# A change to a kernel

A Trainium2 kernel in Tile for eight cores. Each change is traced through the code before it is run; then its result is given, and at the end why.

## The inputs

From the reference program:

~~~python
kernel_name = 'mk_macaron_d1_jaxref_r4_24a286'
~~~

The reference program's inputs, by name, type and shape, before any split over the cores:

~~~text
L0_attn_x: bfloat16 [2, 2048, 256]
L0_attn_Wq: bfloat16 [256, 256]
L0_attn_bq: bfloat16 [256]
L0_attn_Wk: bfloat16 [256, 256]
L0_attn_bk: bfloat16 [256]
L0_attn_Wv: bfloat16 [256, 256]
L0_attn_bv: bfloat16 [256]
L0_attn_Wo: bfloat16 [256, 256]
L0_attn_bo: bfloat16 [256]
L0_ffn_gate_w: bfloat16 [16, 256]
L0_ffn_Wg: bfloat16 [16, 512, 256]
L0_ffn_Wu: bfloat16 [16, 512, 256]
L0_ffn_Wd: bfloat16 [16, 256, 512]
L0_ffn_Ws_g: bfloat16 [512, 256]
L0_ffn_Ws_u: bfloat16 [512, 256]
L0_ffn_Ws_d: bfloat16 [256, 512]
~~~

## The kernel

This version passes the check below.

~~~python
import numpy as np
import ml_dtypes
import concourse.bass as bass
from concourse import mybir
from concourse.libnrt import (
    PhysicalAddress,
    get_dma_mask_from_physical,
    logical_to_physical_core_id,
)
from concourse.kernels.custom_comms.operand import DstId, remote_transfer
BF = mybir.dt.bfloat16
F32 = mybir.dt.float32
I32 = mybir.dt.int32
U32 = mybir.dt.uint32
U16 = mybir.dt.uint16
A = mybir.AluOpType
ACTF = mybir.ActivationFunctionType
AX = mybir.AxisListType
PSUM = bass.MemoryType.PSUM
P = 128
NT = 16
D = 256
FF = 512
T = 16
ITERS = 6
EPS = 1e-5
G4 = ("core_b", "hbm")
SAFE = 64.0
def input_shard_spec():
    return {
        "L0_attn_x": ("core_a", None, None),
        "L0_attn_Wq": (G4, None),
        "L0_attn_Wk": (G4, None),
        "L0_attn_Wv": (G4, None),
        "L0_attn_bq": (G4,),
        "L0_attn_bk": (G4,),
        "L0_ffn_Wg": (G4, None, None),
        "L0_ffn_Wu": (G4, None, None),
        "L0_ffn_Wd": (G4, None, None),
    }
def _consts():
    f = {}
    b = {}
    p = np.arange(P)
    thr = np.zeros((P, ITERS, T), np.float32)
    for k in range(ITERS):
        thr[:, k, :] = np.arange(T) * (2.0 ** (-4 * (k + 1)))
    f["thr"] = thr.reshape(P, -1)
    f["iota16"] = np.tile(np.arange(16, dtype=np.float32), (P, 1))
    f["pidx"] = p.astype(np.float32)[:, None]
    ob = np.zeros((P, 1), np.float32)
    for h in range(4):
        ob[32 * h + 16 : 32 * h + 19] = 1.0
    f["onesb"] = ob
    f["ident"] = np.eye(P, dtype=np.float32)
    sel = np.zeros((P, P), np.float32)
    for m in range(P):
        sel[32 * (m // 32) + 16, m] = 1.0
    f["sel"] = sel
    mm = np.zeros((P, 16), np.float32)
    mm[p, p % 16] = 1.0
    f["maskm"] = mm
    f["mhalf"] = np.full((P, 16), -0.5, np.float32)
    b["ident"] = np.eye(P)
    b["ut"] = (p[:, None] < p[None, :]).astype(np.float32)
    b["tri"] = (p[:, None] <= p[None, :]).astype(np.float32)
    ms = np.zeros((P, P))
    for h in range(4):
        for i in range(16):
            ms[32 * h + i, 32 * h + i] = 1
            ms[32 * h + 16 + i, 32 * h + i] = 1
    b["msum"] = ms
    pq = np.zeros((P, P))
    for h in range(4):
        for i in range(16):
            pq[16 * h + i, 32 * h + i] = 1
        for i in range(8):
            pq[16 * h + 8 + i, 32 * h + 16 + i] = -1
            pq[16 * h + i, 32 * h + 24 + i] = 1
    b["permq"] = pq
    e = np.zeros((P, 2, P))
    for k in range(2):
        e[8 * k + p // 16, k, p] = 1
    b["spread"] = e.reshape(P, 2 * P)
    lq = np.zeros((P, 32))
    lk = np.zeros((P, 32))
    for h in range(4):
        lq[32 * h : 32 * h + 16, h] = 1
        lk[32 * h : 32 * h + 16, 4 + h] = 1
    b["lq"] = lq
    b["lk"] = lk
    theta = 1.0 / 10000.0 ** (np.arange(0, 16, 2) / 16.0)
    ang = np.arange(1, 2049)[None, :] * theta[:, None]
    ang = np.concatenate([ang, ang], 0)
    rope = np.concatenate([np.cos(ang), np.sin(ang)], 0).astype(np.float32)
    return f, b, rope
def _pack(d, np_dt):
    off, cols, c = {}, [], 0
    for k, v in d.items():
        off[k] = (c, v.shape[1])
        cols.append(v)
        c += v.shape[1]
    return off, np.concatenate(cols, 1).astype(np_dt), c
NODE = 128
SYNC = mybir.DependencyInfo(mybir.DependencyClass.Sync, mybir.DependencyReason.DATA)
def _phys(lg, node_id):
    return logical_to_physical_core_id(lg, node_id, trn_type="TRN2")
def exchange(tc, sends, outs, expect, after=()):
    nc = tc.nc
    with tc.collective(
        replica_groups=[list(range(8))], shared_outs=outs, sems=2
    ) as cc:
        passed = cc.remote_sem_update_broadcast(cc.sems[1]).ins
        same = [_phys(l, 0) for l in range(NODE)] == [_phys(l, 1) for l in range(NODE)]
        for arm in tc.SwitchCoreId([mybir.EngineType.Pool], n=NODE if same else 4 * NODE):
            nid = arm.node_id_4 & 1
            ps = arm.pa.phys
            lg = next(l for l in range(NODE) if _phys(l, nid) == ps)
            me = lg % 8
            taken = 0
            trs = []
            for dst_rank, dst, src, n in sends(me):
                pd = _phys(lg - me + dst_rank, nid)
                free = get_dma_mask_from_physical(ps, pd) & ~taken
                mine = [e for e in range(16) if free >> e & 1][:n]
                assert len(mine) == n, (ps, pd, bin(free))
                m = sum(1 << e for e in mine)
                taken |= m
                pa = PhysicalAddress.from_phys(pd)
                trs.append(
                    remote_transfer(
                        dst_ids=[DstId(rid=pa.rid, pnc=pa.pnc)],
                        dma_engine_mask=m,
                        remote_sem=cc.sems[0].sem,
                        src=src,
                        dst=dst,
                    )
                )
            sent = cc.remote_dma_fused(trs)
            for i in after:
                tc.add_manual_dep(sent.ins, i.name, SYNC, reason="sends what these accumulate")
        cc.wait_inc(cc.sems[0], expect, acquire=outs)
        cc.wait_inc(cc.sems[1], passed.remote_sem_inc(), acquire=outs)
def kernel(tc, ins, outs):
    nc = tc.nc
    V, S, G, PE, SP = nc.vector, nc.scalar, nc.gpsimd, nc.tensor, nc.sync
    x = ins["L0_attn_x"][0]
    out = outs[0][:].rearrange("b t d -> (b t) d")
    fc, bc, rope = _consts()
    foff, fdat, fn = _pack(fc, np.float32)
    boff, bdat, bn = _pack(bc, ml_dtypes.bfloat16)
    fdram = nc.inline_tensor(fdat, name="cst_f")
    bdram = nc.inline_tensor(bdat, name="cst_b")
    rdram = nc.inline_tensor(rope, name="cst_rope")
    pid = SP.partition_id()
    own = SP.snap(pid % 4)
    import contextlib
    es = contextlib.ExitStack()
    with es:
        cst = es.enter_context(tc.tile_pool(name="cst", bufs=1))
        pers = es.enter_context(tc.tile_pool(name="pers", bufs=1))
        x_sb = pers.tile([P, NT, D], BF, name="x_sb", tag="rec")
        xv = x.rearrange("(j p) d -> p j d", p=P)
        SP.dma_start(out=x_sb[:, 0:8], in_=xv[:, 0:8])
        S.dma_start(out=x_sb[:, 8:16], in_=xv[:, 8:16])
        cb = cst.tile([P, bn], BF, name="cb")
        S.dma_start(out=cb[:], in_=bdram[:])
        g_sb = cst.tile([20, D], BF, name="g_sb")
        gw = ins["L0_ffn_gate_w"]
        SP.dma_start(out=g_sb[4:20], in_=gw[:])
        SP.dma_start(out=g_sb[0:4], in_=gw[bass.ds(own * 4, 4), :])
        cf = cst.tile([P, fn], F32, name="cf")
        SP.dma_start(out=cf[:], in_=fdram[:])
        x_own = pers.tile([P, 4, D], BF, name="x_own")
        SP.dma_start(
            out=x_own[:],
            in_=x[bass.ds(own * 512, 512), :].rearrange("(a p) d -> p a d", p=P),
        )
        def F(k):
            o, n = foff[k]
            return cf[:, o : o + n]
        def B(k):
            o, n = boff[k]
            return cb[:, o : o + n]
        ident = B("ident")
        ones = cst.tile([P, P], BF, name="ones")
        V.memset(ones[:], 1.0)
        wT = es.enter_context(tc.tile_pool(name="wT", bufs=1))
        sm = es.enter_context(tc.tile_pool(name="sm", bufs=2))
        work = es.enter_context(tc.tile_pool(name="work", bufs=2))
        wes = contextlib.ExitStack()
        wst = wes.enter_context(tc.tile_pool(name="wst", bufs=2))
        wsg = wst.tile([P, 4, D], BF, name="wsg", bufs=1)
        wsu = wst.tile([P, 4, D], BF, name="wsu", bufs=1)
        wsd = wst.tile([P, 2, FF], BF, name="wsd", bufs=1)
        G.dma_start(out=wsg[:], in_=ins["L0_ffn_Ws_g"][:].rearrange("(f p) d -> p f d", p=P))
        G.dma_start(out=wsu[:], in_=ins["L0_ffn_Ws_u"][:].rearrange("(f p) d -> p f d", p=P))
        G.dma_start(out=wsd[:], in_=ins["L0_ffn_Ws_d"][:].rearrange("(k p) f -> p k f", p=P))
        wge, wue, wde = [], [], []
        for e in range(4):
            a = wst.tile([P, 4, D], BF, name="wg", bufs=2)
            G.dma_start(out=a[:], in_=ins["L0_ffn_Wg"][e].rearrange("(f p) d -> p f d", p=P))
            b_ = wst.tile([P, 4, D], BF, name="wu", bufs=2)
            G.dma_start(out=b_[:], in_=ins["L0_ffn_Wu"][e].rearrange("(f p) d -> p f d", p=P))
            c_ = wst.tile([P, 2, FF], BF, name="wd", bufs=2)
            G.dma_start(out=c_[:], in_=ins["L0_ffn_Wd"][e].rearrange("(k p) f -> p k f", p=P))
            wge.append(a), wue.append(b_), wde.append(c_)
        wq_sb = wst.tile([64, 3, D], BF, name="wq_sb", bufs=1)
        for i, n in enumerate(("Wq", "Wk", "Wv")):
            SP.dma_start(out=wq_sb[:, i], in_=ins["L0_attn_" + n][:])
        bqk = wst.tile([64, 2], BF, name="bqk", bufs=1)
        SP.dma_start(out=bqk[:, 0:1], in_=ins["L0_attn_bq"][:].unsqueeze(1))
        SP.dma_start(out=bqk[:, 1:2], in_=ins["L0_attn_bk"][:].unsqueeze(1))
        bv_sb = wst.tile([P, 2], BF, name="bv_sb", bufs=1)
        SP.dma_start(out=bv_sb[:], in_=ins["L0_attn_bv"][:].rearrange("(k p) -> p k", p=P))
        bo_sb = wst.tile([1, D], BF, name="bo_sb", bufs=1)
        SP.dma_start(out=bo_sb[:], in_=ins["L0_attn_bo"][:].unsqueeze(0))
        wo_nat = wst.tile([P, 2, D], BF, name="wo_nat", bufs=1)
        SP.dma_start(out=wo_nat[:], in_=ins["L0_attn_Wo"][:].rearrange("(k p) i -> p k i", p=P))
        tab = [nc.dram_tensor(f"tab{i}", [2048, 264], U16) for i in range(2)]
        accd = [nc.dram_tensor(f"accd{i}", [2048, D], BF) for i in range(2)]
        zero = cst.tile([P, D], BF, name="zero")
        G.memset(zero[:], 0.0)
        for i in range(2):
            SP.dma_start(
                out=accd[i][:].rearrange("(p j) d -> p j d", p=P), in_=zero[:].unsqueeze(1).to_broadcast([P, NT, D])
            )
        wgT = wT.tile([P, 4, 2, FF], BF, name="wgT")
        wuT = wT.tile([P, 4, 2, FF], BF, name="wuT")
        wdT = wT.tile([P, 4, 4, D], BF, name="wdT")
        wsgT = wT.tile([P, 2, FF], BF, name="wsgT")
        wsuT = wT.tile([P, 2, FF], BF, name="wsuT")
        wsdT = wT.tile([P, 4, D], BF, name="wsdT")
        wqkT = wT.tile([P, 2, 2, P], BF, name="wqkT")
        wvT = wT.tile([P, 2, 64], BF, name="wvT")
        woT = wT.tile([P, 4, D], BF, name="woT")
        bqk_pad = wT.tile([P, 2], F32, name="bqk_pad")
        btot = wT.tile([1, D], BF, name="btot")
        gT = wT.tile([P, 2, 20], BF, name="gT")
        gTf = wT.tile([P, 2, 16], F32, name="gTf")
        gs = wT.tile([P, 20], F32, name="gs")
        def rstd_of(mv, n):
            ve = sm.tile([P, n], F32, name=f"ve{n}")
            G.tensor_scalar(out=ve[:], in0=mv[:, :, 1], scalar1=EPS, scalar2=None, op0=A.add)
            r = sm.tile([P, n], F32, name=f"rstd{n}")
            G.tensor_tensor(out=r[:], in0=ve[:], in1=F("mhalf")[:, :n], op=A.pow)
            return r
        def ln_stats(src, n):
            st = sm.tile([P, n, 6], F32, name=f"st{n}")
            mv = sm.tile([P, n, 2], F32, name=f"mv{n}")
            for j in range(n):
                V.bn_stats(out=st[:, j], in_=src[:, j])
                V.bn_aggr(out=mv[:, j], in_=st[:, j])
            r = rstd_of(mv, n)
            nm = sm.tile([P, n], F32, name=f"nm{n}")
            V.scalar_tensor_tensor(out=nm[:], in0=mv[:, :, 0], scalar=-1.0, in1=r[:], op0=A.mult, op1=A.mult)
            return mv, r, nm
        def transpose_w2(ps, src, dst, eng):
            t = ps.tile([P, 2, FF], BF, tag="tr", bufs=2, name="trt")
            for kd in range(2):
                for f in range(4):
                    PE.transpose(t[:, kd, f * P : f * P + P], src[:, f, kd * P : kd * P + P], ident)
            eng(dst, t[:])
        def transpose_wd(ps, src, dst, eng):
            t = ps.tile([P, 4, D], BF, tag="tr", bufs=2, name="trt")
            for f in range(4):
                for kd in range(2):
                    PE.transpose(t[:, f, kd * P : kd * P + P], src[:, kd, f * P : f * P + P], ident)
            eng(dst, t[:])
        def softmax16(lg, n, width, off):
            mx = sm.tile([P, n], F32, name=f"mx{n}")
            V.tensor_reduce(out=mx[:], in_=lg[:, :, off : off + 16], axis=AX.X, op=A.max)
            V.tensor_tensor(out=lg, in0=lg, in1=mx[:].unsqueeze(2).to_broadcast([P, n, width]), op=A.subtract)
            S.activation(out=lg, in_=lg, func=ACTF.Exp)
            sm_ = sm.tile([P, n], F32, name=f"sum{n}")
            V.tensor_reduce(out=sm_[:], in_=lg[:, :, off : off + 16], axis=AX.X, op=A.add)
            V.reciprocal(out=sm_[:], in_=sm_[:])
            V.tensor_tensor(out=lg, in0=lg, in1=sm_[:].unsqueeze(2).to_broadcast([P, n, width]), op=A.mult)
        def topk(ps, sc):
            thr = sm.tile([P, 4, T], F32, name="thr")
            lo = sm.tile([P, 4], F32, name="lo")
            V.tensor_copy(out=thr[:], in_=F("thr")[:, 0:T].unsqueeze(1).to_broadcast([P, 4, T]))
            for k in range(ITERS):
                cnt = ps.tile([P, 4 * T], F32, tag="e", bufs=2, name="cnt")
                cmp = work.tile([P, NT, 4, T], BF, name="cmp")
                for hf in range(2):
                    js = slice(8 * hf, 8 * hf + 8)
                    V.tensor_tensor(
                        out=cmp[:, js],
                        in0=sc[:, js].unsqueeze(3).to_broadcast([P, 8, 4, T]),
                        in1=thr[:].unsqueeze(1).to_broadcast([P, 8, 4, T]),
                        op=A.is_ge,
                    )
                    for j in range(8 * hf, 8 * hf + 8):
                        PE.matmul(cnt[:], ones[:], cmp[:, j].rearrange("p e t -> p (e t)"), start=(j == 0), stop=(j == NT - 1))
                cand = sm.tile([P, 4, T], F32, name="cand")
                V.scalar_tensor_tensor(
                    out=cand[:], in0=cnt[:].rearrange("p (e t) -> p e t", e=4), scalar=255.5, in1=thr[:],
                    op0=A.is_ge, op1=A.mult,
                )
                lo = sm.tile([P, 4], F32, name="lo")
                V.tensor_reduce(out=lo[:], in_=cand[:], axis=AX.X, op=A.max)
                if k + 1 < ITERS:
                    thr = sm.tile([P, 4, T], F32, name="thr")
                    V.tensor_tensor(
                        out=thr[:],
                        in0=lo[:].unsqueeze(2).to_broadcast([P, 4, T]),
                        in1=F("thr")[:, (k + 1) * T : (k + 2) * T].unsqueeze(1).to_broadcast([P, 4, T]),
                        op=A.add,
                    )
            hi = sm.tile([P, 4], F32, name="hi")
            V.tensor_scalar(out=hi[:], in0=lo[:], scalar1=2.0 ** (-4 * ITERS), scalar2=None, op0=A.add)
            scv = sc.rearrange("p j e -> p e j")
            M = sm.tile([P, 4, 2, NT], BF, name="M")
            ge = sm.tile([P, 4, NT], BF, name="ge")
            V.tensor_tensor(out=M[:, :, 0], in0=scv, in1=hi[:].unsqueeze(2).to_broadcast([P, 4, NT]), op=A.is_ge)
            V.tensor_tensor(out=ge[:], in0=scv, in1=lo[:].unsqueeze(2).to_broadcast([P, 4, NT]), op=A.is_ge)
            V.tensor_tensor(out=M[:, :, 1], in0=ge[:], in1=M[:, :, 0], op=A.subtract)
            mf = M[:].rearrange("p e c j -> p (e c j)")
            cs = ps.tile([P, 2, P], F32, tag="e", bufs=2, name="cs")
            PE.matmul(cs[:, 0], ones[:], mf, start=True, stop=True)
            PE.matmul(cs[:, 1], B("ut"), mf, start=True, stop=True)
            tot = sm.tile([P, P], F32, name="tot")
            V.tensor_copy(out=tot[:], in_=cs[:, 0])
            inc = sm.tile([P, P], F32, name="inc")
            V.tensor_tensor_scan(out=inc[:], data0=tot[:], data1=tot[:], initial=0.0, op0=A.add, op1=A.bypass)
            exc = sm.tile([P, 4, 2 * NT], F32, name="exc")
            ef = exc[:].rearrange("p e c -> p (e c)")
            V.tensor_tensor(out=ef, in0=inc[:], in1=tot[:], op=A.subtract)
            pw = sm.tile([P, 4, 2 * NT], F32, name="pw")
            V.tensor_tensor(out=pw[:], in0=exc[:], in1=exc[:, :, 0:1].to_broadcast([P, 4, 2 * NT]), op=A.subtract)
            pwf = pw[:].rearrange("p e c -> p (e c)")
            V.tensor_tensor(out=pwf, in0=pwf, in1=cs[:, 1], op=A.add)
            V.tensor_tensor(out=pwf, in0=pwf, in1=mf, op=A.mult)
            pos = sm.tile([P, 4, NT], F32, name="pos")
            V.tensor_tensor(out=pos[:], in0=pw[:, :, 0:NT], in1=pw[:, :, NT : 2 * NT], op=A.add)
            V.scalar_tensor_tensor(out=pos[:], in0=ge[:], scalar=-4096.0, in1=pos[:], op0=A.mult, op1=A.add)
            V.tensor_scalar(out=pos[:], in0=pos[:], scalar1=4096.0, scalar2=None, op0=A.add)
            return pos
        def route(ps, pos):
            pf = pos[:].rearrange("p e j -> p (e j)")
            pi = sm.tile([P, 64], I32, name="pi")
            V.tensor_copy(out=pi[:], in_=pf)
            hi = sm.tile([P, 64], I32, name="chi")
            lo = sm.tile([P, 64], I32, name="clo")
            V.tensor_scalar(out=hi[:], in0=pi[:], scalar1=4, scalar2=None, op0=A.logical_shift_right)
            V.tensor_scalar(out=lo[:], in0=pi[:], scalar1=15, scalar2=None, op0=A.bitwise_and)
            io = F("iota16").unsqueeze(1).to_broadcast([P, 64, 16])
            Ah = work.tile([P, 64, 16], BF, name="Ah", bufs=1)
            Bl = work.tile([P, 64, 2, 16], BF, name="Bl", bufs=1)
            V.tensor_tensor(out=Ah[:], in0=hi[:].unsqueeze(2).to_broadcast([P, 64, 16]), in1=io, op=A.is_equal)
            b0 = work.tile([P, 64, 16], BF, name="b0", bufs=1)
            V.tensor_tensor(out=b0[:], in0=lo[:].unsqueeze(2).to_broadcast([P, 64, 16]), in1=io, op=A.is_equal)
            V.tensor_scalar(out=Bl[:, :, 0], in0=b0[:], scalar1=F("pidx"), scalar2=None, op0=A.mult)
            for e in range(4):
                G.tensor_tensor(
                    out=Bl[:, 16 * e : 16 * e + 16, 1], in0=b0[:, 16 * e : 16 * e + 16],
                    in1=F("iota16").unsqueeze(2).to_broadcast([P, 16, 16]), op=A.mult,
                )
            t16 = ps.tile([16, 4, 32], F32, tag="e", bufs=2, name="t16")
            for e in range(4):
                for j in range(NT):
                    c = 16 * e + j
                    PE.matmul(t16[:, e], Ah[:, c], Bl[:, c].rearrange("p a b -> p (a b)"), start=(j == 0), stop=(j == NT - 1))
            t16s = sm.tile([16, 128], BF, name="t16s")
            V.tensor_copy(out=t16s[:], in_=t16[:].rearrange("p a b -> p (a b)"))
            sp = ps.tile([P, 2, 128], F32, tag="e", bufs=2, name="sp")
            so, _ = boff["spread"]
            for k in range(2):
                PE.matmul(sp[:, k], cb[0:16, so + k * P : so + k * P + P], t16s[:], start=True, stop=True)
            pr = sm.tile([P, 16, 16], F32, name="pr")
            V.tensor_tensor(
                out=pr[:], in0=sp[:].rearrange("p k (c b) -> p (k c) b", b=16),
                in1=F("maskm").unsqueeze(1).to_broadcast([P, 16, 16]), op=A.mult,
            )
            rr = sm.tile([P, 8, 2], F32, name="rr")
            V.tensor_reduce(out=rr[:].rearrange("p a b -> p (a b)"), in_=pr[:], axis=AX.X, op=A.add)
            idx = sm.tile([P, 2, 4], I32, name="idx")
            V.scalar_tensor_tensor(
                out=idx[:].rearrange("p k e -> p (k e)"), in0=rr[:, :, 1], scalar=128.0, in1=rr[:, :, 0], op0=A.mult, op1=A.add
            )
            return idx
        def ffn(ps, stage, sc, xoT, base, x2f=None):
            pos = topk(ps, sc)
            idx = route(ps, pos)
            xg = []
            for e in range(4):
                for k in range(2):
                    t = work.tile([P, 264], U16, name="xg", bufs=8)
                    G.indirect_dma_start(
                        out=t[:], out_offset=None, in_=tab[stage][:],
                        in_offset=bass.IndirectOffsetOnAxis(ap=idx[:, k, e : e + 1].bitcast(U32), axis=0),
                    )
                    xg.append(t)
            def glu(xT, wg, wu, n, hname):
                h = work.tile([P, 4, n], BF, name=hname, tag="h", bufs=2)
                step = 512 // n
                for f0 in range(0, 4, step):
                    gp = ps.tile([P, step, n], F32, tag="g", bufs=2, name="gp")
                    up = ps.tile([P, step, n], F32, tag="u", bufs=2, name="up")
                    for w, o in ((wg, gp), (wu, up)):
                        for f in range(step):
                            for kd in range(2):
                                PE.matmul(
                                    o[:, f], w[:, kd, (f0 + f) * P : (f0 + f + 1) * P], xT[:, kd],
                                    start=(kd == 0), stop=(kd == 1),
                                )
                    ga = work.tile([P, step, n], BF, name="ga", bufs=3)
                    S.activation(out=ga[:], in_=gp[:], func=ACTF.Gelu)
                    V.scalar_tensor_tensor(
                        out=h[:, f0 : f0 + step], in0=ga[:], scalar=0.5, in1=up[:], op0=A.mult, op1=A.mult
                    )
                return h
            hs = glu(xoT, wsgT, wsuT, 512, "hs")
            acc = pers.tile([P, 4, D], F32, name="acc")
            for a2 in range(2):
                o = ps.tile([P, 2, D], F32, tag="e", bufs=2, name="so")
                for a in range(2):
                    for f in range(4):
                        PE.matmul(
                            o[:, a], hs[:, f, (2 * a2 + a) * P : (2 * a2 + a + 1) * P], wsdT[:, f],
                            start=(f == 0), stop=(f == 3),
                        )
                V.tensor_tensor(out=acc[:, 2 * a2 : 2 * a2 + 2], in0=o[:], in1=base[:, 2 * a2 : 2 * a2 + 2], op=A.add)
            scat = []
            for e in range(4):
                tp = ps.tile([P, 2, 256], BF, tag="tr", bufs=2, name="tp")
                for kd in range(2):
                    for k in range(2):
                        PE.transpose(tp[:, kd, k * P : k * P + P], xg[2 * e + k][:, kd * P : kd * P + P].bitcast(BF), ident)
                xgT = work.tile([P, 2, 256], BF, name="xgT")
                V.tensor_copy(out=xgT[:], in_=tp[:])
                h = glu(xgT, wgT[:, e], wuT[:, e], 256, "he")
                o = ps.tile([P, 2, D], F32, tag="e", bufs=2, name="eop")
                for k in range(2):
                    for f in range(4):
                        PE.matmul(o[:, k], h[:, f, k * P : k * P + P], wdT[:, e, f], start=(f == 0), stop=(f == 3))
                for k in range(2):
                    w = xg[2 * e + k][:, 256:264].bitcast(F32)[:, e : e + 1]
                    eo = work.tile([P, D], BF, name="eo", bufs=4)
                    S.activation(out=eo[:], in_=o[:, k], func=ACTF.Copy, scale=w)
                    sd = G.indirect_dma_start(
                        out=accd[stage][:], out_offset=bass.IndirectOffsetOnAxis(ap=idx[:, k, e : e + 1].bitcast(U32), axis=0),
                        in_=eo[:], in_offset=None, compute_op=A.add,
                    ).ins
                    if k == 1:
                        tc.declare_no_dep(sd, scat[-1], reason="the two halves of one expert's slots hold different tokens")
                    for o_ in scat[2 * e - 2 : 2 * e] if e else []:
                        tc.add_manual_dep(sd, o_.name, SYNC, reason="accumulates after the previous expert")
                    scat.append(sd)
            rec = pers.tile([P, 4, 4, D], BF, name="rec", tag="rec")
            def sends(me):
                b0 = me - me % 4
                return [
                    (b0 + w, rec[:, me % 4], accd[stage][512 * w : 512 * w + 512, :].rearrange("(a p) d -> p a d", p=P), 4)
                    for w in range(4)
                ]
            exchange(tc, sends, [rec[:]], 16, scat[-2:])
            res = pers.tile([P, 4, D], F32, name="res")
            for a2 in range(2):
                o = ps.tile([P, 2, D], F32, tag="e", bufs=2, name="rs")
                for s in range(4):
                    PE.matmul(
                        o[:].rearrange("p a d -> p (a d)"), ident,
                        rec[:, s, 2 * a2 : 2 * a2 + 2].rearrange("p a d -> p (a d)"),
                        start=(s == 0), stop=(s == 3),
                    )
                V.tensor_tensor(out=res[:, 2 * a2 : 2 * a2 + 2], in0=o[:], in1=acc[:, 2 * a2 : 2 * a2 + 2], op=A.add)
            return res
        with tc.tile_pool(name="ps1", bufs=1, space=PSUM) as ps, tc.tile_pool(name="f1", bufs=1) as f1:
            g0 = ps.tile([P, 2, 20], BF, tag="tr", bufs=2, name="g0")
            for kd in range(2):
                PE.transpose(g0[:, kd], g_sb[:, kd * P : kd * P + P], ident[0:20, 0:20])
            V.tensor_copy(out=gT[:], in_=g0[:])
            V.tensor_copy(out=gTf[:], in_=g0[:, :, 4:20])
            g1 = ps.tile([P, 20], F32, tag="e", bufs=2, name="g1")
            for kd in range(2):
                PE.matmul(g1[:], ones[:], gT[:, kd], start=(kd == 0), stop=(kd == 1))
            V.tensor_copy(out=gs[:], in_=g1[:])
            raw = ps.tile([P, NT, 20], F32, tag="e", bufs=2, name="raw")
            for q in range(4):
                t = ps.tile([P, 2, 512], BF, tag="tr", bufs=2, name="xt")
                for kd in range(2):
                    for j in range(4):
                        PE.transpose(t[:, kd, j * P : j * P + P], x_sb[:, 4 * q + j, kd * P : kd * P + P], ident)
                xT = work.tile([P, 2, 512], BF, name="xT")
                S.copy(out=xT[:], in_=t[:])
                for j in range(4):
                    for kd in range(2):
                        PE.matmul(raw[:, 4 * q + j], xT[:, kd, j * P : j * P + P], gT[:, kd], start=(kd == 0), stop=(kd == 1))
            mv, rs, nm = ln_stats(x_sb, NT)
            lg = f1.tile([P, NT, 20], F32, name="lg")
            V.tensor_tensor(
                out=lg[:], in0=nm[:].unsqueeze(2).to_broadcast([P, NT, 20]),
                in1=gs[:].unsqueeze(1).to_broadcast([P, NT, 20]), op=A.mult,
            )
            lr = f1.tile([P, NT, 20], F32, name="lr")
            V.tensor_tensor(out=lr[:], in0=raw[:], in1=rs[:].unsqueeze(2).to_broadcast([P, NT, 20]), op=A.mult)
            V.tensor_tensor(out=lg[:], in0=lg[:], in1=lr[:], op=A.add)
            softmax16(lg[:], NT, 20, 4)
            tabs = work.tile([P, NT, 264], U16, name="tabs", tag="st", bufs=1)
            V.tensor_copy(out=tabs[:, :, 256:264].bitcast(F32), in_=lg[:, :, 0:4])
            for j in range(NT):
                S.activation(
                    out=tabs[:, j, 0:256].bitcast(BF), in_=x_sb[:, j], func=ACTF.Identity, scale=rs[:, j : j + 1], bias=nm[:, j : j + 1]
                )
            SP.dma_start(out=tab[0][:].rearrange("(j p) c -> p j c", p=P), in_=tabs[:])
            mvo, rso, nmo = ln_stats(x_own, 4)
            xno = f1.tile([P, 4, D], BF, name="xno")
            for a in range(4):
                V.tensor_scalar(
                    out=xno[:, a], in0=x_own[:, a], scalar1=rso[:, a : a + 1], scalar2=nmo[:, a : a + 1], op0=A.mult, op1=A.add
                )
            t = ps.tile([P, 2, 512], BF, tag="tr", bufs=2, name="xt")
            for kd in range(2):
                for a in range(4):
                    PE.transpose(t[:, kd, a * P : a * P + P], xno[:, a, kd * P : kd * P + P], ident)
            xnoT = f1.tile([P, 2, 512], BF, name="xnoT")
            S.copy(out=xnoT[:], in_=t[:])
            sc_copy = lambda o, i: S.copy(out=o, in_=i)
            transpose_w2(ps, wsg, wsgT[:], sc_copy)
            transpose_w2(ps, wsu, wsuT[:], sc_copy)
            transpose_wd(ps, wsd, wsdT[:], sc_copy)
            for e in range(4):
                transpose_w2(ps, wge[e], wgT[:, e], sc_copy)
                transpose_w2(ps, wue[e], wuT[:, e], sc_copy)
                transpose_wd(ps, wde[e], wdT[:, e], sc_copy)
            x1 = ffn(ps, 0, lg[:, :, 0:4], xnoT[:], x_own)
            for i in range(2):
                t = ps.tile([P, 2, P], F32, tag="e", bufs=2, name="wqp")
                for kd in range(2):
                    PE.matmul(t[:, kd], wq_sb[:, i, kd * P : kd * P + P], B("permq")[0:64], start=True, stop=True)
                S.copy(out=wqkT[:, i], in_=t[:])
            t = ps.tile([P, 2, 64], F32, tag="e", bufs=2, name="wvp")
            for kd in range(2):
                PE.matmul(t[:, kd], wq_sb[:, 2, kd * P : kd * P + P], ident[0:64, 0:64], start=True, stop=True)
            S.copy(out=wvT[:], in_=t[:])
            t = ps.tile([P, 2], F32, tag="e", bufs=2, name="bqp")
            PE.matmul(t[:], B("permq")[0:64], bqk[:], start=True, stop=True)
            V.tensor_copy(out=bqk_pad[:], in_=t[:])
            wop = wst.tile([P, 2, 16, 32], BF, name="wop", bufs=1)
            V.memset(wop[:], 0.0)
            V.tensor_copy(out=wop[:, :, :, 0:16], in_=wo_nat[:].rearrange("p k (h i) -> p k h i", i=16))
            for s in range(4):
                t = ps.tile([P, D], BF, tag="tr", bufs=2, name="wot")
                for k in range(2):
                    PE.transpose(t[:, k * P : k * P + P], wop[:, k, 4 * s : 4 * s + 4].rearrange("p h i -> p (h i)"), ident)
                S.copy(out=woT[:, s], in_=t[:])
            wnT = wst.tile([P, 2, D], BF, name="wnT", bufs=1)
            t = ps.tile([P, 2, D], BF, tag="tr", bufs=2, name="wnt")
            for ki in range(2):
                for ko in range(2):
                    PE.transpose(t[:, ki, ko * P : ko * P + P], wo_nat[:, ko, ki * P : ki * P + P], ident)
            S.copy(out=wnT[:], in_=t[:])
            t = ps.tile([1, D], F32, tag="e", bufs=2, name="btp")
            for ki in range(2):
                PE.matmul(t[:], bv_sb[:, ki : ki + 1], wnT[:, ki], start=(ki == 0), stop=(ki == 1))
            V.tensor_tensor(out=btot[:], in0=t[:], in1=bo_sb[:], op=A.add)
            mv1, rs1, nm1 = ln_stats(x1, 4)
            xn1 = f1.tile([P, 4, D], BF, name="xn1")
            for a in range(4):
                V.tensor_scalar(
                    out=xn1[:, a], in0=x1[:, a], scalar1=rs1[:, a : a + 1], scalar2=nm1[:, a : a + 1], op0=A.mult, op1=A.add
                )
            t = ps.tile([P, 2, 512], BF, tag="tr", bufs=2, name="xt")
            for kd in range(2):
                for a in range(4):
                    PE.transpose(t[:, kd, a * P : a * P + P], xn1[:, a, kd * P : kd * P + P], ident)
            xn1T = pers.tile([P, 2, 512], BF, name="xn1T")
            S.copy(out=xn1T[:], in_=t[:])
        wes.close()
        xall = pers.tile([P, 4, 2, 512], BF, name="xall", tag="part")
        exchange(
            tc,
            lambda me: [
                (me - me % 4 + w, xall[:, me % 4].rearrange("p k t -> p (k t)"), xn1T[:].rearrange("p k t -> p (k t)"), 4)
                for w in range(4)
            ],
            [xall[:]],
            16,
        )
        recy = pers.tile([P, 4, 512], BF, name="recy")
        with tc.tile_pool(name="at", bufs=1) as at:
            ropet = work.tile([P, 2048], F32, name="ropet", tag="st", bufs=1)
            for h in range(4):
                SP.dma_start(out=ropet[32 * h : 32 * h + 32], in_=rdram[:])
            Qt = at.tile([P, 2048], BF, name="Qt")
            Kt = at.tile([P, 2048], BF, name="Kt")
            Vt = at.tile([P, NT, 4, 32], BF, name="Vt")
            V.memset(Vt[:], 1.0)
            yT = at.tile([P, 4, 512], BF, name="yT")
            def qkv(ps, o, wide, parts=(0, 1, 2)):
                tb = slice(o * 512, o * 512 + 512)
                for i in parts:
                    if i == 2:
                        tv = ps.tile([P, 4, 64], F32, tag="O", bufs=2, name="tv")
                        for a in range(4):
                            for kd in range(2):
                                PE.matmul(tv[:, a], xall[:, o, kd, a * P : a * P + P], wvT[:, kd], start=(kd == 0), stop=(kd == 1))
                        V.tensor_copy(
                            out=Vt[:, 4 * o : 4 * o + 4, :, 0:16], in_=tv[:].rearrange("p a (h i) -> p a h i", i=16)
                        )
                        continue
                    dst = (Qt, Kt)[i]
                    if wide:
                        t3 = ps.tile([P, 3, 512], F32, tag="S", bufs=2, name="pj")
                        t, t2 = t3[:, 0], t3[:, 1]
                    else:
                        t = ps.tile([P, 512], F32, tag="O", bufs=2, name="pj1")[:]
                    for kd in range(2):
                        PE.matmul(t, wqkT[:, i, kd], xall[:, o, kd], start=(kd == 0), stop=(kd == 1))
                    tr = at.tile([P, 512], BF, name="qkr", bufs=3)
                    V.scalar_tensor_tensor(
                        out=tr[:], in0=t, scalar=bqk_pad[:, i : i + 1], in1=ropet[:, tb], op0=A.add, op1=A.mult,
                    )
                    if not wide:
                        t2 = ps.tile([P, 512], F32, tag="O", bufs=2, name="rt1")[:]
                    PE.matmul(t2, B("msum"), tr[:], start=True, stop=True)
                    if i == 1:
                        V.tensor_scalar(out=dst[:, tb], in0=t2, scalar1=F("onesb"), scalar2=None, op0=A.add)
                    elif wide:
                        S.copy(out=dst[:, tb], in_=t2)
                    else:
                        V.tensor_copy(out=dst[:, tb], in_=t2)
            def groups_of(Q):
                bk = [[(kt, h, 0, 0, 512)] for kt in range(4 * Q) for h in range(4)]
                d = 4 * Q
                bk += [[(d, h, 0, 0, 512)] for h in range(4)]
                bk += [[(d + 1, h, 0, 128, 384), (d + 3, h, 384, 384, 128)] for h in range(4)]
                bk += [[(d + 2, h, 0, 256, 256)] for h in range(4)]
                n = len(bk) - 4
                return [bk[i : min(i + 3, n)] for i in range(0, n, 3)] + [bk[n : n + 2], bk[n + 2 :]]
            def attention(ps, order, before):
                final = order[-1]
                def emit_s(Q, g):
                    t = ps.tile([P, 3, 512], F32, tag="S", bufs=2, name="St")
                    for n, bank in enumerate(g):
                        for kt, h, off, c0, w in bank:
                            PE.matmul(
                                t[:, n, off : off + w], Kt[32 * h : 32 * h + 32, kt * P : kt * P + P],
                                Qt[32 * h : 32 * h + 32, Q * 512 + c0 : Q * 512 + c0 + w], start=True, stop=True,
                            )
                    p = at.tile([P, 3, 512], BF, name="Pt", bufs=6)
                    wd = g[0][-1][2] + g[0][-1][4]
                    S.activation(out=p[:, 0 : len(g), 0:wd], in_=t[:, 0 : len(g), 0:wd], func=ACTF.Exp, scale=0.25)
                    offs = {}
                    for n, bank in enumerate(g):
                        for kt, h, off, c0, w in bank:
                            if kt >= 4 * Q:
                                offs.setdefault(off, []).append(n)
                    for off, ns in offs.items():
                        v = p[:, ns[0] : ns[-1] + 1, off : off + P]
                        V.tensor_tensor(
                            out=v, in0=v, in1=B("tri").unsqueeze(1).to_broadcast([P, len(ns), P]), op=A.mult
                        )
                    return [(bank, p[:, n]) for n, bank in enumerate(g)]
                def norm(Q, O, c):
                    w = c[1] - c[0]
                    cs = slice(*c)
                    dn = at.tile([P, w], F32, name=f"dn{w}", bufs=1)
                    V.stream_shuffle(dn[:], O[:, cs], [16 + i % 16 for i in range(32)])
                    rd = at.tile([P, w], F32, name=f"rd{w}", bufs=1)
                    V.reciprocal(out=rd[:], in_=dn[:])
                    V.tensor_tensor(out=yT[:, Q, cs], in0=O[:, cs], in1=rd[:], op=A.mult)
                def emit_pv(Q, quad, O, first):
                    for i in range(len(quad[0][0])):
                        for bank, p in quad:
                            kt, h, off, c0, w = bank[i]
                            PE.matmul(
                                O[32 * h : 32 * h + 32, c0 : c0 + w], Vt[:, kt, h], p[:, off : off + w],
                                start=(kt == 0), stop=(kt == 4 * Q + 2), skip_group_check=True,
                            )
                    kt, _, _, _, w = quad[0][0][0]
                    if w == 256:
                        norm(Q, O, (256, 512) if Q == final else (0, 512))
                    elif w == 384 and Q == final:
                        norm(Q, O, (0, 256))
                pend = []
                def flush(keep):
                    while len(pend) >= 4 + keep:
                        emit_pv(pend[0][0], [(b_, p_) for _, b_, p_, _ in pend[:4]], pend[0][3], False)
                        del pend[:4]
                for Q in order:
                    O = ps.tile([P, 512], F32, tag="O", bufs=2, name="O")
                    for n, g in enumerate(groups_of(Q)):
                        for f in before.get((Q, n), ()):
                            f()
                        pend += [(Q, b_, p_, O) for b_, p_ in emit_s(Q, g)]
                        flush(3)
                flush(0)
            flag = at.tile([1, 1], I32, name="flag")
            def guard(ps):
                n2 = ps.tile([P, 512], F32, tag="O", bufs=2, name="n2")
                for c in range(4):
                    for t, w, i in ((Qt, "lq", 0), (Kt, "lk", 1)):
                        sq = at.tile([P, 512], BF, name="sq", bufs=2)
                        V.tensor_tensor(out=sq[:], in0=t[:, c * 512 : c * 512 + 512], in1=t[:, c * 512 : c * 512 + 512], op=A.mult)
                        PE.matmul(n2[32 * c : 32 * c + 32], B(w), sq[:], start=(i == 0), stop=(i == 1), skip_group_check=True)
                nm_ = at.tile([P, 1], F32, name="n2m")
                V.tensor_reduce(out=nm_[:], in_=n2[:], axis=AX.X, op=A.max)
                nt = ps.tile([1, P], F32, tag="O", bufs=2, name="n2t")
                PE.transpose(nt[:], nm_[:], F("ident"))
                n8 = at.tile([1, 32], F32, name="n8")
                V.tensor_reduce(out=n8[:], in_=nt[:].rearrange("p (c k) -> p k c", c=4), axis=AX.X, op=A.max)
                n4 = at.tile([1, 4], F32, name="n4")
                V.tensor_tensor(out=n4[:], in0=n8[:, 0:4], in1=n8[:, 4:8], op=A.mult)
                n1 = at.tile([1, 1], F32, name="n1")
                V.tensor_reduce(out=n1[:], in_=n4[:], axis=AX.X, op=A.max)
                V.tensor_scalar(out=flag[:], in0=n1[:], scalar1=(4.0 * SAFE) ** 2, scalar2=None, op0=A.is_gt)
            def true_max():
                with tc.tile_pool(name="psm", bufs=1, space=PSUM) as ps:
                    red = at.tile([P, 64, 4], F32, name="red")
                    V.memset(red[:], -1e30)
                    for h in range(4):
                        for qt in range(NT):
                            for c in range(qt // 4 + 1):
                                n = min(4, qt + 1 - 4 * c) * P
                                t = ps.tile([P, 512], F32, tag="m", bufs=4, name="mt")
                                PE.matmul(
                                    t[:, 0:n], Qt[32 * h : 32 * h + 32, qt * P : qt * P + P],
                                    Kt[32 * h : 32 * h + 32, c * 512 : c * 512 + n], start=True, stop=True,
                                )
                                if c == qt // 4:
                                    V.scalar_tensor_tensor(
                                        out=t[:, n - P : n], in0=B("ut"), scalar=-1e30, in1=t[:, n - P : n], op0=A.mult, op1=A.add
                                    )
                                V.tensor_reduce(out=red[:, 16 * h + qt, c : c + 1], in_=t[:, 0:n], axis=AX.X, op=A.max)
                    mneg = at.tile([P, 64], F32, name="mneg")
                    V.tensor_reduce(out=mneg[:], in_=red[:], axis=AX.X, op=A.max)
                    V.tensor_scalar(out=mneg[:], in0=mneg[:], scalar1=-1.0, scalar2=None, op0=A.mult)
                    for i in range(3):
                        hb = at.tile([P, 64], BF, name="hb", bufs=1)
                        V.tensor_copy(out=hb[:], in_=mneg[:])
                        V.tensor_tensor(out=mneg[:], in0=mneg[:], in1=hb[:], op=A.subtract)
                        t = ps.tile([64, P], BF, tag="m", bufs=4, name="mtt")
                        PE.transpose(t[:], hb[:], ident)
                        hs_ = at.tile([64, P], BF, name="hs_", bufs=1)
                        V.tensor_copy(out=hs_[:], in_=t[:])
                        for h in range(4):
                            SP.dma_start(
                                out=Qt[32 * h + 16 + i : 32 * h + 17 + i, :].rearrange("o (a b) -> o a b", a=NT), in_=hs_[16 * h : 16 * h + 16, :]
                            )
            with tc.tile_pool(name="ps3", bufs=1, space=PSUM) as ps:
                qkv(ps, 0, True)
                qkv(ps, 1, True)
                attention(
                    ps, (1, 0, 2, 3),
                    {
                        (1, 1): [lambda: qkv(ps, 2, False, (0,))],
                        (1, 4): [lambda: qkv(ps, 2, False, (1,))],
                        (1, 7): [lambda: qkv(ps, 2, False, (2,))],
                        (0, 1): [lambda: qkv(ps, 3, False, (0,))],
                        (0, 2): [lambda: qkv(ps, 3, False, (1,))],
                        (2, 1): [lambda: qkv(ps, 3, False, (2,))],
                        (3, 5): [lambda: guard(ps)],
                    },
                )
            bad = nc.values_load(flag[0:1, 0:1], min_val=0, max_val=1)
            with tc.If(bad):
                true_max()
                with tc.tile_pool(name="ps5", bufs=1, space=PSUM) as ps:
                    attention(ps, (0, 1, 2, 3), {})
            exchange(
                tc,
                lambda me: [(me - me % 4 + w, recy[:, me % 4], yT[:, w], 4) for w in range(4)],
                [recy[:]],
                16,
            )
        with tc.tile_pool(name="ps4", bufs=1, space=PSUM) as ps, tc.tile_pool(name="f2", bufs=1) as f2:
            x2 = pers.tile([P, 4, D], F32, name="x2")
            for a2 in range(2):
                o = ps.tile([P, 2, D], F32, tag="e", bufs=2, name="wo")
                for a in range(2):
                    for s in range(4):
                        PE.matmul(
                            o[:, a], recy[:, s, (2 * a2 + a) * P : (2 * a2 + a + 1) * P], woT[:, s], start=(s == 0), stop=False
                        )
                    PE.matmul(o[:, a], ones[0:1, :], btot[:], start=False, stop=True)
                V.tensor_tensor(out=x2[:, 2 * a2 : 2 * a2 + 2], in0=o[:], in1=x1[:, 2 * a2 : 2 * a2 + 2], op=A.add)
            mv2, rs2, nm2 = ln_stats(x2, 4)
            xn2 = f2.tile([P, 4, D], F32, name="xn2")
            for a in range(4):
                V.tensor_scalar(
                    out=xn2[:, a], in0=x2[:, a], scalar1=rs2[:, a : a + 1], scalar2=nm2[:, a : a + 1], op0=A.mult, op1=A.add
                )
            xn2b = pers.tile([P, 4, D], BF, name="xn2b")
            S.copy(out=xn2b[:], in_=xn2[:])
            xn2T = f2.tile([P, 2, 512], F32, name="xn2T")
            xn2Tb = f2.tile([P, 2, 512], BF, name="xn2Tb")
            for kd in range(2):
                t = ps.tile([P, 512], F32, tag="tr", bufs=2, name="x2t")
                for a in range(4):
                    PE.transpose(t[:, a * P : a * P + P], xn2[:, a, kd * P : kd * P + P], F("ident"))
                V.tensor_copy(out=xn2T[:, kd], in_=t[:])
                S.copy(out=xn2Tb[:, kd], in_=t[:])
            lp = ps.tile([P, 4, 16], F32, tag="e", bufs=2, name="lp")
            for a in range(4):
                for kd in range(2):
                    PE.matmul(lp[:, a], xn2T[:, kd, a * P : a * P + P], gTf[:, kd], start=(kd == 0), stop=(kd == 1))
            lg2 = f2.tile([P, 4, 16], F32, name="lg2")
            V.tensor_copy(out=lg2[:], in_=lp[:])
            softmax16(lg2[:], 4, 16, 0)
            scs = pers.tile([P, 4, 4, 4], F32, name="scs")
            V.tensor_copy(out=scs[:], in_=lg2[:].rearrange("p a (w e) -> p w a e", w=4))
            scr = pers.tile([P, 4, 4, 4], F32, name="scr")
            xr = pers.tile([P, 4, 4, D], BF, name="xr", tag="rec")
            def sends2(me):
                b0, o = me - me % 4, me % 4
                r = []
                for w in range(4):
                    r.append((b0 + w, scr[:, o].rearrange("p a e -> p (a e)"), scs[:, w].rearrange("p a e -> p (a e)"), 1))
                    r.append((b0 + w, xr[:, o].rearrange("p a d -> p (a d)"), xn2b[:].rearrange("p a d -> p (a d)"), 3))
                return r
            exchange(tc, sends2, [scr[:], xr[:]], 16)
            t2v = tab[1][:].rearrange("(j p) c -> p j c", p=P)
            SP.dma_start(out=t2v[:, :, 0:256], in_=xr[:].rearrange("p o a d -> p (o a) d").bitcast(U16))
            sc2 = f2.tile([P, NT, 4], F32, name="sc2")
            V.tensor_copy(out=sc2[:], in_=scr[:].rearrange("p o a e -> p (o a) e"))
            S.dma_start(out=t2v[:, :, 256:264], in_=sc2[:].bitcast(U16))
            y = ffn(ps, 1, sc2[:], xn2Tb[:], x2)
            yb = pers.tile([P, 4 * D], BF, name="yb")
            V.tensor_copy(out=yb[:], in_=y[:].rearrange("p a d -> p (a d)"))
            yall = work.tile([P, 8, 4 * D], BF, name="yall", tag="st", bufs=1)
            with tc.collective(replica_groups=[list(range(8))], shared_outs=[yall[:]], sems=1) as cc:
                (recv,) = cc.sems
                inc = cc.remote_dma_broadcast_einops(yall[:], yb[:], remote_sem=recv, repeat="R p f -> S p R f")
                cc.wait_inc(recv, inc, acquire=[yall[:]])
            ov = out.rearrange("(r a p) d -> p r a d", r=8, p=P)
            for i, eng in enumerate((SP, S)):
                for r in range(4 * i, 4 * i + 4):
                    eng.dma_start(out=ov[:, r], in_=yall[:, r].rearrange("p (a d) -> p a d", d=D))
~~~

## The check

Each version is built for the chip and then run in the instruction-level simulator with its race detector on. The run must end, and the outputs must be finite and agree with the reference within bounds. A version can fail by a data race, a semaphore race, a deadlock, NaN or inf, wrong values, a read of memory that it has not written, or a refusal by the build. The simulator fills memory that was never written with NaN and refuses most reads of bytes that still belong to an earlier tile. Tile gives a tile its slot at its first write; tiles of one tag take their slots in the order in which the code first writes them, while other ready work may be reordered; a deadlock over slots is found when the kernel is built. The race detector takes semaphore waits and drains, with what follows from them, as order. Queue order serves between TensorE's matmuls and transposes, except in the row-tile case below; on another engine it does not order a compute instruction's write after an earlier compute instruction's read, whatever the distance. It also counts as data races, when nothing orders them, two engines on one PSUM bank and 32-partition quadrant, reads included; two matmuls from different row tiles of one tiling mode into one bank and quadrant; and two Pool instructions in which different Q7 cores both read or both write the same 16 partitions, the cores being counted from each operand's start partition. A wait on an engine's compute instruction covers its earlier compute instructions. Most reads of SBUF or PSUM bytes last written under another tensor's name are refused, padding included.

## Change 1, to the kernel above

~~~diff
--- before.py
+++ after.py
@@ -110,7 +110,6 @@
     with tc.collective(
         replica_groups=[list(range(8))], shared_outs=outs, sems=2
     ) as cc:
-        passed = cc.remote_sem_update_broadcast(cc.sems[1]).ins
         same = [_phys(l, 0) for l in range(NODE)] == [_phys(l, 1) for l in range(NODE)]
         for arm in tc.SwitchCoreId([mybir.EngineType.Pool], n=NODE if same else 4 * NODE):
             nid = arm.node_id_4 & 1
@@ -140,7 +139,6 @@
             for i in after:
                 tc.add_manual_dep(sent.ins, i.name, SYNC, reason="sends what these accumulate")
         cc.wait_inc(cc.sems[0], expect, acquire=outs)
-        cc.wait_inc(cc.sems[1], passed.remote_sem_inc(), acquire=outs)
 def kernel(tc, ins, outs):
     nc = tc.nc
     V, S, G, PE, SP = nc.vector, nc.scalar, nc.gpsimd, nc.tensor, nc.sync
~~~

### Trace

1. The hunks.
 - Hunk 1 deletes `passed = cc.remote_sem_update_broadcast(cc.sems[1]).ins`, the only increment of `cc.sems[1]`, sent to every core of `replica_groups=[list(range(8))]`.
 - Hunk 2 deletes `cc.wait_inc(cc.sems[1], passed.remote_sem_inc(), acquire=outs)`, the only wait on it.
 - `sems=2` stays. No tile, PSUM bank, pool tag, shape or index changes. `exchange` is called four times: `rec` in stage 0, `xall`, `recy`, `scr`/`xr`, and a fifth time for `rec` in stage 1, so five in all.

2. Is a name or a wait left dangling? `passed` was used only in the deleted wait. Increment and wait went together, so no wait starves on `sems[1]`. The second semaphore is allocated and idle. Whether the builder objects to that is not in the printed lines.

3. Does the data wait still count correctly? Core 0 in `sends(0)`: b0 = 0, w = 0..3, four engines each, destinations 0..3. Core 0 receives from cores 0, 1, 2 and 3, four engines each: 4 x 4 = 16, and `cc.wait_inc(cc.sems[0], expect, acquire=outs)` has expect 16. Core 5 (b0 = 4) receives from 4..7, again 16. In `sends2` each sender gives 1 + 3 = 4 engines, so 16 again. All data of one's own four is covered by the full count, which is what the Trainium skill's DMA page asks for: only the full increment means that the bytes have landed. The received bytes are therefore complete without the removed wait.

4. What did the removed pair order, then? The collective is declared over eight cores, while the data goes only within 0..3 and within 4..7. The deleted broadcast reached all eight, and its wait wanted one update from every one of them. It was the only printed signal by which core 0 learned, before leaving an exchange, that cores 4..7 had come into the body of that same exchange. The name `passed` fits: a core sends it once it is past the collective's entry.

5. Is there an entry handshake for it to protect? A remote write into `rec` needs the receiver to have released the slot (`x_sb` has tag "rec" too) before the sender writes. The printed code has no such line, so it lies in `tc.collective`, whose peers wait for ready signals. These are semaphore increments among the eight cores of the group. How the unseen code numbers or rotates those semaphores is not printed.

6. Run by hand over two exchanges. Exchange 1: all eight cores signal ready. Core 0 has eight readies, enters, sends, gets its 16 from cores 0..3 and leaves. Core 1..3's data proves that those cores passed the entry wait. Nothing from 4..7 has been awaited by core 0. Core 0 goes on to attention weights, then to exchange 2 (`xall`), and signals ready for it to all eight. Core 4 may still stand at the entry wait of exchange 1, having its own, say, seven readies with core 5's late in arriving. Core 0's second ready then brings the count to eight: the wait is met by another increment than the one meant for it.

7. Is there a line that closes this? The remaining wait on `sems[0]` covers only four senders. Nothing else crosses the halves until the last collective, where `remote_dma_broadcast_einops` writes `yall` from all eight ranks; there receipt from every rank itself proves that each has passed, and it has `sems=1` with no second signal. That contrast shows why only the four-wide `exchange` had the extra one. So nothing closes step 6 between exchanges 1 and 2, 2 and 3, 3 and 4, 4 and 5, or 5 and the broadcast.

8. What else could follow? With core 4 entering early, its write into core 5's `rec[:, 0]` could precede the release of `x_sb` there, a data race. That comes only after the wrong increment has met the wait. Hang: increments are not lost, so counts are still reached. Values: with simulated cores at near equal pace the numbers would probably be right.

9. Weighing. The lost order between the halves concerns semaphore increments first, on every one of the five exchanges, and a detector working from waits sees it whatever the timing. The data race in step 8 is a consequence. The remaining doubt is the unseen entry handshake of `tc.collective`, which could be per-pair or separately numbered, in which case the version would pass. The forecast is a semaphore race.

Verdict before the run: it fails with a semaphore race (chance of passing: 13 in 100).

### Result

The version failed with a semaphore race.

~~~text
concourse.bass_interp.WorkerRaceCondition: Worker process crashed during simulation: 5 (exit code 1), 6 (exit code 1), 7 (exit code 1)
Worker 5 raised bass_rust.SemaphoreRace: core 1 (I-1722) increments semaphore 255:monotonic_255 from 16 to 18 and is ordered neither after Pool (I-1117)'s wait for it >= 16 nor after core 4 (I-1112) (incremented it to 2), core 6 (I-1112) (incremented it to 4), core 5 (I-1112) (incremented it to 6), core 2 (I-1112) (incremented it to 8), core 7 (I-1112) (incremented it to 10), core 1 (I-1112) (incremented it to 12), core 0 (I-1112) (incremented it to 14), core 3 (I-1112) (incremented it to 16), which that wait counted: on hardware it may land first and be what that wait saw instead.
(The other workers' errors are in this exception's `raised`, and on stderr.)
~~~

## Why change 1 failed

Another version passed the same check. Against the failing version:

~~~diff
--- before.py
+++ after.py
@@ -108,7 +108,7 @@
 def exchange(tc, sends, outs, expect, after=()):
     nc = tc.nc
     with tc.collective(
-        replica_groups=[list(range(8))], shared_outs=outs, sems=2
+        replica_groups=[list(range(8))], shared_outs=outs, sems=1, alternate_barrier_sems=True
     ) as cc:
         same = [_phys(l, 0) for l in range(NODE)] == [_phys(l, 1) for l in range(NODE)]
         for arm in tc.SwitchCoreId([mybir.EngineType.Pool], n=NODE if same else 4 * NODE):
~~~

The message decides the rule: an increment from another core that a `>=` wait did not count must be ordered after that wait or after the increments that it counted. On core 4, Pool `I-1117` waits for `monotonic_255` >= 16, met by eight `I-1112` increments of 2 (8 x 2 = 16). Core 1's `I-1722` takes it to 18: the entry signal of the next collective on the same barrier semaphore, as the repair, which changes only the barrier semaphores and an idle slot, bears out. The data of `exchange` stays within 0..3 and 4..7, so nothing orders core 1's next signal after core 4's wait or after the eight increments that it counted. In the passing kernel the deleted `remote_sem_update_broadcast(cc.sems[1])` and the `wait_inc` on it did.

The repair's `alternate_barrier_sems=True` puts neighbouring collectives on different barrier semaphores, as its name says. A semaphore comes round again only after a barrier between, which counts signals sent after each core's earlier wait. That cures the ordering; `sems=1` only drops the idle slot.

Core 1 sends its second signal, by Pool's order, after its own first wait, which counted all eight first signals. An early pass on core 4 therefore still means that every core was ready. On a chip the late signal would do no harm, the message's "may land first" notwithstanding: only the checker objects.

The trace in hindsight. The forecast was right. Step 6 decided it, on an unprinted barrier; the message confirms a shared semaphore, 8 x 2 = 16.

Step 1, "called four times": five calls from four sites, as its end says.

Step 4, "before leaving an exchange": `wait_inc` itself holds no engine here; step 6's "gets its 16 from cores 0..3 and leaves" errs likewise, and its "Nothing from 4..7 has been awaited by core 0" overlooks core 0's entry wait, which counted their first signals.

Step 7, "Nothing else crosses the halves": the entry signals of all eight cores do, as the message lists.

Step 8, "could precede the release of `x_sb` there, a data race": a second signal follows its sender's wait for all eight first signals, so core 5 had already signalled ready. Step 9's "The data race in step 8 is a consequence" falls with it.

The result settles step 9's doubt about separately numbered handshakes; they share one semaphore.

To carry over. When a change drops a group-wide acknowledgement from a collective whose data stays in a subgroup, check what orders each core's next entry signal after every peer's previous entry wait on that same semaphore, or after the increments which that wait counted.
